# A change to a kernel

A Trainium2 kernel in raw Bass. Each change is traced through the code before it is run; then its result is given, and at the end why.

## The inputs

From the reference program:

~~~python
kernel_name = 'mk_cond_seq_d2_seqx_r8_b1f871'
~~~

The reference program's inputs, by name, type and shape:

~~~text
x: float32 [2, 512, 128]
cond_1024: float32 [2, 128]
L0_cond_norm1_w: float32 [128]
L0_cond_film1_w: float32 [128, 256]
L0_cond_film1_b: float32 [256]
L0_cond_q_w: float32 [128, 128]
L0_cond_q_b: float32 [128]
L0_cond_k_w: float32 [128, 128]
L0_cond_k_b: float32 [128]
L0_cond_v_w: float32 [128, 128]
L0_cond_v_b: float32 [128]
L0_cond_proj_w: float32 [128, 128]
L0_cond_proj_b: float32 [128]
L0_cond_norm2_w: float32 [128]
L0_cond_film2_w: float32 [128, 256]
L0_cond_film2_b: float32 [256]
L0_cond_mlp_w1: float32 [128, 512]
L0_cond_mlp_b1: float32 [512]
L0_cond_mlp_w2: float32 [512, 128]
L0_cond_mlp_b2: float32 [128]
L1_cond_W_ada: float32 [128, 128]
L1_cond_b_ada: float32 [128]
L1_cond_ln1_g: float32 [128]
L1_cond_ln1_b: float32 [128]
L1_cond_Wqkv: float32 [3072, 128]
L1_cond_qn_g: float32 [64]
L1_cond_qn_b: float32 [64]
L1_cond_kn_g: float32 [64]
L1_cond_kn_b: float32 [64]
L1_cond_Wout: float32 [128, 1024]
L1_cond_mlp_g: float32 [128]
L1_cond_mlp_b: float32 [128]
L1_cond_Wgate: float32 [8, 128]
L1_cond_fc1s: float32 [8, 512, 128]
L1_cond_b1s: float32 [8, 512]
L1_cond_fc2s: float32 [8, 128, 512]
L1_cond_b2s: float32 [8, 128]
~~~

## The kernel

This version passes the check below. Parts that the changes do not touch are left out, as marked.

~~~python
from contextlib import ExitStack
import concourse.bass as bass
from concourse import mybir
P = 128
F32 = mybir.dt.float32
F32R = mybir.dt.float32r
BF16 = mybir.dt.bfloat16
I32 = mybir.dt.int32
ALU = mybir.AluOpType
ACT = mybir.ActivationFunctionType
AX = mybir.AxisListType.X
BYTES = {F32: 4, F32R: 4, BF16: 2, I32: 4}
# ... lines 13 to 25 left out
def film_attention_then_expert_choice(
# ... lines 27 to 30 left out
    B, N, D = x.shape
    TOK = B * N
    TC = TOK // P
    NC = N // P
    HD = qn_g.shape[0]
# ... lines 36 to 40 left out
    E, DD, _ = fc1s.shape
    CAP = TOK // E
    DC = DD // P
    UNITS = H * B
# ... lines 45 to 52 left out
    assert D == P and CAP == P and B == 2 and NC == 4 and HD == 64 and HC == DC == 4 and E == 8
    ctx = ExitStack()
    with ctx:
        class Area:
            def __init__(self, start):
                self.at = start
            def __call__(self, name, shape, dt=F32):
                size = BYTES[dt]
                for n in shape[1:]:
                    size *= n
                t = nc.alloc_sbuf_tensor_at(name, shape, dt, offset=self.at)
                self.at += (size + 31) // 32 * 32
                return t
        def sem(name):
            return ctx.enter_context(nc.semaphore(name))
        pair0 = ctx.enter_context(nc.psum_tensor("pair0", [P, 2, 512], F32))
        bank = [pair0[:, 0, :], pair0[:, 1, :]]
        bank += [ctx.enter_context(nc.psum_tensor(f"bank{i}", [P, 512], F32)) for i in range(2, 6)]
        pair = ctx.enter_context(nc.psum_tensor("pair", [P, 2, 512], F32))
        bank += [pair[:, 0, :], pair[:, 1, :]]
        keep = Area((nc.sbuf_base + 31) // 32 * 32)
        ident = keep("ident", [P, P])
# ... lines 75 to 81 left out
        affine = keep("affine", [P, 3, 2, B])
        silu = keep("silu", [P, 3, B])
        x_att = keep("x_att", [P, TC, D])
# ... lines 85 to 91 left out
        area_start = keep.at
        early = Area(area_start)
        x_in = early("x_in", [P, TC, D])
        h_T = early("h_T", [P, TOK])
        h_hi = early("h_hi", [P, TOK], F32R)
        h_lo = early("h_lo", [P, TOK], F32R)
# ... lines 98 to 101 left out
        qT0 = early("qT0", [P, TOK])
        kT0 = early("kT0", [P, TOK])
        v0 = early("v0", [P, TC, D])
        oT0 = early("oT0", [P, TOK])
        u0 = Area(mlp_start)("u0", [P, HC, TOK])
        x_mid = early("x_mid", [P, TC, D])
        p0 = early("p0", [P, 2, N])
# ... lines 109 to 127 left out
        experts = Area(fc_start)
# ... lines 129 to 131 left out
        fc2_T = experts("fc2_T", [P, E, DC, D])
        b2_all = experts("b2_all", [P, E, D])
        loop = Area(max(early.at, experts.at))
        wqkv_raw = Area(loop.at)("wqkv_raw", [P, WC, D])
# ... lines 136 to 139 left out
        qk_sq = loop("qk_sq", [P, NC, 2, HD])
        qk_ss = loop("qk_ss", [P, NC, 2])
        qk_ms = loop("qk_ms", [P, NC, 2])
        qk_rstd = loop("qk_rstd", [P, NC, 2])
        qk_n = loop("qk_n", [P, 2, NC, 2, HD])
        v_new = loop("v_new", [P, 2, NC, D])
        v_s = loop("v_s", [P, PER, NC, D])
        kq32 = loop("kq32", [P, 2, N // 2])
        q_s = loop("q_s", [P, 2, 2, N], F32R)
        k_s = loop("k_s", [P, 2, 2, N], F32R)
        k_low = loop("k_low", [P, 2, 2, N], F32R)
        negmax = loop("negmax", [P, 4])
        probs = loop("probs", [P, 2, N])
        probs_T = loop("probs_T", [P, 2, NC, P])
        row_sum = loop("row_sum", [P, 2, NC])
        o_rec = loop("o_rec", [P, NC])
        moe = Area(loop2_start)
        moe2 = Area(w_start)
        onehot = moe("onehot", [P, TC, E, CAP], F32R)
        onehot_T = moe("onehot_T", [P, E, TOK], F32R)
        tn = moe2("tn", [P, TC, D])
        tn_hi = moe2("tn_hi", [P, TC, D], F32R)
# ... lines 162 to 172 stand in the diff
        gate_x = moe("gate_x", [P, TC, E])
        gate_m = moe("gate_m", [P, 2, TC])
        gate_r = moe("gate_r", [P, TC, E, 2], F32R)
        at_least = moe("at_least", [P, TC, CANDS, E], BF16)
        above = moe("above", [P, TC, E], BF16)
        ties = moe("ties", [P, TC, E], BF16)
        taken = moe("taken", [P, TC, E], BF16)
        rank = moe("rank", [P, TC, E])
        slot_of = moe("slot_of", [P, TC, E])
        need = moe("need", [P, E])
        thr = moe("thr", [P, E], I32)
        digit = moe("digit", [P, E], I32)
        cand = moe("cand", [P, CANDS, E], I32)
        next_offset = moe("next_offset", [P, CANDS, E], I32)
        hit = moe("hit", [P, CANDS, E])
        next_base = moe("next_base", [P, CANDS, E], I32)
        offset = moe("offset", [P, 2, CANDS, E])
        w_rows = Area(area_start + 20 * E * D)("w_rows", [E, 2, N])
        w_slot = moe("w_slot", [P, E])
        early_in, late_in, film1_in, film2_in, wada_in, x_loaded, qkv_in, bcast_in, mlp_in, wqkv_in, wout_in, fc_in = (
            sem(n) for n in ("early_in", "late_in", "film1_in", "film2_in", "wada_in", "x_loaded", "qkv_in", "bcast_in", "mlp_in",
                             "wqkv_in", "wout_in", "fc_in"))
        proj_in = sem("proj_in")
        consts = sem("consts")
        act_step, dve_step, pool_step = sem("act_step"), sem("dve_step"), sem("pool_step")
        cols_T, cols_ready, cond_exp, silu_ready, film1_done, ada_done, affine_ready = (
            sem(n) for n in ("cols_T", "cols_ready", "cond_exp", "silu_ready", "film1_done",
                             "ada_done", "affine_ready"))
        norm_in, norm_sq, norm_ss, norm_rstd, norm_done, norm_T, h_act, h_dve, h_split = (
            sem(n) for n in ("norm_in", "norm_sq", "norm_ss", "norm_rstd", "norm_done", "norm_T",
                             "h_act", "h_dve", "h_split"))
        xpb_ready, xmb_ready = sem("xpb_ready"), sem("xmb_ready")
        qkv0_done, q0_ready, k0_ready, v0_ready = (
            sem(n) for n in ("qkv0_done", "q0_ready", "k0_ready", "v0_ready"))
        s0_done, max0_done, exp0_done, p0_ready, pT0_done, pT0_copied, o0_done, o0_copied, proj0_done, mid_ready = (
            sem(n) for n in ("s0_done", "max0_done", "exp0_done", "p0_ready", "pT0_done", "pT0_copied",
                             "o0_done", "o0_copied", "proj0_done", "mid_ready"))
        u0_done, gelu0_done, y0_done = sem("u0_done"), sem("gelu0_done"), sem("y0_done")
        wT_done, wT_copied, w_summed, w_centred, w_split = (
            sem(n) for n in ("wT_done", "wT_copied", "w_summed", "w_centred", "w_split"))
        qkv_done, sq_done, ss_done, rstd_done, normed, v_taken, v_placed = (
            sem(n) for n in ("qkv_done", "sq_done", "ss_done", "rstd_done", "normed", "v_taken", "v_placed"))
        kqT_done, kq_affine, highs_done, lows_done, q_hi_moved, split_done, o_normed = (
            sem(n) for n in ("kqT_done", "kq_affine", "highs_done", "lows_done", "q_hi_moved", "split_done",
                             "o_normed"))
        o_rec_done = sem("o_rec_done")
        sq_summed = sem("sq_summed")
        scores_done, max_done, exp_done, probsT_done, probs_copied, pv_done = (
            sem(n) for n in ("scores_done", "max_done", "exp_done", "probsT_done", "probs_copied", "pv_done"))
        xaT_done, xaT_act, xaT_dve, logits_done, logits_sub, gate_exp, gate_ready = (
            sem(n) for n in ("xaT_done", "xaT_act", "xaT_dve", "logits_done", "logits_sub", "gate_exp",
                             "gate_ready"))
        tn_means, tn_centred, tn_ss, tn_split = (
            sem(n) for n in ("tn_means", "tn_centred", "tn_ss", "tn_split"))
        digit_step, cmp_done, count_done = sem("digit_step"), sem("cmp_done"), sem("count_done")
        masks_ready, ranks_done, taken_ready, slots_done, slots_ready, hot_dve, hot_pool, gate_split = (
            sem(n) for n in ("masks_ready", "ranks_done", "taken_ready", "slots_done", "slots_ready",
                             "hot_dve", "hot_pool", "gate_split"))
        fcT_done, fcT_copied = sem("fcT_done"), sem("fcT_copied")
        xg_done, xg_ready, wslot_done, wslot_ready, hotT_done, hotT_copied = (
# ... lines 233 to 239 stand in the diff
        def in_banks(p):
            two = pair0 if isinstance(p, int) and p == 1 else pair
            return two[:, :, :].rearrange("p a (c w) -> p (a c) w", c=2)
        def piece_at(t, p_in, lo=0, hi=P):
            half = p_in % 2 * (N // 2)
            return t[lo:hi, p_in // 2 % 2, :, half:half + N // 2]
        def group_unused(p, p_in):
            return 4 * (p - 2) if p_in % 2 == 0 else 4 * (p - 3)
        def attended(b):
            return UNITS - (B - 1 - b) * PER // B
        POOL_HEADS = H * 3 // 4
        QK_BANKS, WOUT_BANKS, V_BANKS = 2 * KC // 4, KC // 4, H // 4
        W_BANKS = QK_BANKS + WOUT_BANKS + V_BANKS
        def col(name, i=0):
            return cols[:, ROWS[name][0] + i:ROWS[name][0] + i + 1]
        as_row = lambda v: v.rearrange("(a d) -> a d", d=P)
        late_at = lambda name: ROWS[name][0] - EARLY
        early_loads = [(early_rows[ROWS[name][0]:ROWS[name][0] + ROWS[name][1], :], src) for name, src in (
            ("cond", cond), ("norm1_w", as_row(norm1_w)), ("film1_b", as_row(film1_b)), ("q_b", as_row(q_b)),
            ("k_b", as_row(k_b)))]
        late_loads = [(late_rows[late_at(name):late_at(name) + ROWS[name][1], :], src) for name, src in (
            ("norm2_w", as_row(norm2_w)), ("film2_b", as_row(film2_b)),
# ... lines 262 to 264 left out
        for name, halves in (("kq_g", (kn_g, qn_g)), ("kq_b", (kn_b, qn_b))):
            r = late_at(name)
            for half, v in enumerate(halves):
                late_loads.append((late_rows[r:r + 1, half * HD:half * HD + HD], v.rearrange("(a d) -> a d", a=1)))
        block = ctx.enter_context(nc.Block())
        @block.sync
        def _(sp):
            for dst, src in early_loads:
                sp.dma_start(dst, src).then_inc(early_in, 16)
            sp.dma_start(film1[:, :], film1_w).then_inc(film1_in, 16)
            for t, src in ((wq0, q_w), (wk0, k_w), (wv0, v_w)):
                sp.dma_start(t[:, :], src).then_inc(qkv_in, 16)
            for t, src in ((vb0, v_b), (pb0, proj_b), (mb0, mlp_b2)):
                sp.dma_start(t[:, :], src.rearrange("(a d) -> a d", a=1).to_broadcast([P, D]))\
                  .then_inc(bcast_in, 16)
            sp.dma_start(wada[:, :], W_ada).then_inc(wada_in, 16)
            for dst, src in late_loads:
                sp.dma_start(dst, src).then_inc(late_in, 16)
            sp.dma_start(film2[:, :], film2_w).then_inc(film2_in, 16)
            sp.dma_start(wp0[:, :], proj_w).then_inc(proj_in, 16)
            sp.dma_start(w10[:, :], mlp_w1).then_inc(mlp_in, 16)
            sp.dma_start(w20[:, :, :], mlp_w2.rearrange("(c p) d -> p c d", p=P)).then_inc(mlp_in, 16)
            sp.dma_start(wout[:, :], Wout).then_inc(wout_in, 16)
            sp.dma_start(wgate[:, :], Wgate).then_inc(wout_in, 16)
            sp.wait_ge(qkv_done, 1)
            sp.wait_ge(h_split, 2)
            sp.wait_ge(w_split, 3)
            sp.dma_start(fc1_raw[:, :, :, :], fc1s.rearrange("e (c p) d -> p e c d", p=P)).then_inc(fc_in, 16)
# ... lines 293 to 299 stand in the diff
        @block.gpsimd
        def _(pool):
            steps = [0]
            def link(ins):
                steps[0] += 1
                ins.then_inc(pool_step, 1)
                pool.wait_ge(pool_step, steps[0])
            link(pool.memset(ident[:, :], 0.0))
            pool.affine_select(out=ident[:, :], in_=ident[:, :], compare_op=ALU.not_equal, fill=1.0, base=0,
                               pattern=[[-1, P]], channel_multiplier=1).then_inc(consts, 1)
            pool.memset(minus_half[:, :], -0.5).then_inc(consts, 1)
            link(pool.memset(ones_bf[:, :], 1.0))
            pool.affine_select(out=before_bf[:, :], in_=ones_bf[:, :], compare_op=ALU.is_gt, fill=0.0, base=0,
                               pattern=[[1, P]], channel_multiplier=-1).then_inc(consts, 1)
            pool.iota(iota_row[:, :], [[1, P]], base=0, channel_multiplier=0,
                      allow_small_or_imprecise_dtypes=True).then_inc(consts, 1)
            pool.wait_ge(consts, 4)
            link(pool.memset(k_low[HD:P, :, :, :].bitcast(F32), 0.0))
            pool.wait_ge(consts, 2)
            def norm_scale(k, b, eps):
                pool.wait_ge(norm_ss, 2 * k + b + 1)
                at = slice(b * NC, b * NC + NC)
                link(pool.tensor_scalar(meansq[:, at], sumsq[:, at], 1.0 / D, eps, ALU.mult, ALU.add))
# ... lines 323 to 329 left out
            pool.tensor_tensor(x_in[:, :, :], x_in[:, :, :], bias(pb0), ALU.add).then_inc(xpb_ready, 1)
# ... lines 331 to 333 left out
            pool.tensor_tensor(x_mid[:, :, :], x_mid[:, :, :], bias(mb0), ALU.add).then_inc(xmb_ready, 1)
            pool.wait_ge(w_summed, 1)
            for t in range(2):
                at = slice(t * HD, t * HD + HD)
                last = pool.tensor_tensor(w_all[:, :, at], w_all[:, :, at],
                                          spread(wmean[:, :, t], [P, H, HD]), ALU.add)
            last.then_inc(w_centred, 1)
            pool.wait_ge(w_centred, 2)
            def weights_low(lo, hi):
                pool.tensor_tensor(w_lo[:, lo:hi, :], w_all[:, lo:hi, :], w_hi[:, lo:hi, :].bitcast(F32),
                                   ALU.subtract).then_inc(w_split, 1)
# ... lines 345 to 355 left out
            def piece_low(p, p_in, scales_before):
# ... lines 357 to 359 left out
                for lo, dst in ((HD, q_s), (0, k_low)):
                    hi = lo + HD
                    pool.tensor_tensor(piece_at(dst, p_in, lo, hi), kq32[lo:hi, :, :],
                                       piece_at(k_s, p_in, lo, hi).bitcast(F32), ALU.subtract)\
# ... lines 364 to 380 left out
            for b in range(B):
                at = slice(b * NC, b * NC + NC)
                pool.wait_ge(tn_means, NC * (b + 1))
                pool.tensor_tensor(tn[:, at, :], x_att[:, at, :], spread(centre[:, at], [P, NC, D]), ALU.add)\
                    .then_inc(tn_centred, 1)
            pool.wait_ge(tn_ss, TC)
            link(pool.tensor_scalar(meansq[:, :], sumsq[:, :], 1.0 / D, EPS1, ALU.mult, ALU.add))
            link(pool.tensor_tensor(rstd[:, :], meansq[:, :], minus_half[:, :], ALU.pow))
            link(pool.tensor_tensor(tn[:, :, :], tn[:, :, :], spread(rstd[:, :], [P, TC, D]), ALU.mult))
            link(pool.tensor_copy(tn_hi[:, :, :], tn[:, :, :]))
            pool.tensor_tensor(tn_lo[:, :, :], tn[:, :, :], tn_hi[:, :, :].bitcast(F32), ALU.subtract)\
# ... lines 392 to 399 left out
        def _(act):
# ... lines 401 to 409 left out
            act.activation(silu[:, 0, :], cols[:, 0:B], ACT.Exp, scale=-1.0).then_inc(cond_exp, 1)
            def into_h(k):
# ... lines 412 to 414 left out
                act.activation(h_T[:, 0:N], bank[1][:, :], ACT.Identity, bias=affine[:, k, 1, 0:1],
                               scale=affine[:, k, 0, 0:1]).then_inc(h_act, 1)
            into_h(0)
            for b in range(B):
                act.wait_ge(qkv0_done, 3 * b + 2)
                act.activation(kT0[:, b * N:b * N + N], bank[5 + b][:, :], ACT.Identity, bias=col("k_b"))\
                   .then_inc(k0_ready, 1)
            def turned0(g):
                act.wait_ge(pT0_done, g + 1)
                wait(act, o0_done, g - 1)
                act.activation(pT0[:, g % 2, :, :].rearrange("p c n -> p (c n)"), bank[3 + g % 2][:, :],
                               ACT.Copy).then_inc(pT0_copied, 1)
# ... lines 427 to 435 left out
            for b in range(B):
                act.wait_ge(mid_ready, b + 1)
                square(x_mid, b)
            def copy_weights(n):
                act.wait_ge(wT_done, n + 1)
                src = bank[5 + n % 3]
                if n < QK_BANKS:
                    t, h0 = (1, 0)[n * 4 // KC], n * 8 % H
                    act.activation(w_all[:, h0:h0 + 8, t * HD:t * HD + HD],
                                   src[:, :].rearrange("p (h d) -> p h d", d=HD), ACT.Copy)\
                       .then_inc(wT_copied, 1)
                elif n < QK_BANKS + WOUT_BANKS:
                    m = n - QK_BANKS
                    act.activation(wout_T[:, 4 * m:4 * m + 4, :].rearrange("p c d -> p (c d)"), src[:, :],
                                   ACT.Copy).then_inc(wT_copied, 1)
                else:
# ... lines 452 to 454 left out
                    act.activation(heads[:, m % 2, :, :],
                                   src[:, :].rearrange("p (h d) -> p h d", d=D), ACT.Copy)\
# ... lines 457 to 460 left out
            for n in range(B * HC):
                b, c = n // HC, n % HC
                act.wait_ge(u0_done, n + 1)
                act.activation(u0[:, c, b * N:b * N + N], bank[3 + n % 2][:, :], ACT.Gelu,
# ... lines 465 to 467 left out
                if n == V_BANKS:
                    act.wait_ge(wT_done, W_BANKS + 1)
                    act.activation(wgate_T[:, :], bank[6][:, 0:E], ACT.Copy).then_inc(wT_copied, 1)
# ... lines 471 to 477 left out
            def piece_in(p, p_in):
# ... lines 479 to 484 left out
                act.activation(v_new[:, p_in % 2, :, :], qkv[:, :, 2 * HD:2 * HD + D], ACT.Copy)\
                   .then_inc(v_taken, 1)
            def piece_place(p, p_in):
# ... lines 488 to 490 left out
                act.activation(v_s[:, heads:heads + 2, chunks:chunks + 2, :],
                               v_new[:, p_in % 2, :, :].rearrange("p (c h) d -> p h c d", h=2), ACT.Copy)\
# ... lines 493 to 505 left out
            def copy_probs(g, c):
                wait(act, probsT_done, g + 1)
                wait(act, pv_done, g - 1)
                act.activation(probs_T[:, c % 2, :, :].rearrange("p c n -> p (c n)"), bank[2 + c % 2][:, :],
                               ACT.Copy).then_inc(probs_copied, 1)
# ... lines 511 to 537 left out
            for b in range(B):
                act.wait_ge(o_normed, attended(b))
                for t in range(b * NC, b * NC + NC):
                    act.activation(tn_sq[:, t, :], x_att[:, t, :], ACT.Identity, scale=-1.0 / D,
                                   accum_out=centre[:, t:t + 1]).then_inc(tn_means, 1)
                if b == 0:
                    act.wait_ge(xaT_done, 1)
                    act.activation(xa_T[:, 0:N], bank[6], ACT.Copy).then_inc(xaT_act, 1)
# ... lines 546 to 551 left out
                act.activation(tn_sq[:, t, :], tn[:, t, :], ACT.Square, accum_out=sumsq[:, t:t + 1])\
                   .then_inc(tn_ss, 1)
            for n in range(2 * E):
                act.wait_ge(fcT_done, n + 1)
                dst = fc1_T[:, n, :] if n < E else fc2_T[:, n - E, :, :].rearrange("p c d -> p (c d)")
                act.activation(dst, bank[1 + n % 4][:, :], ACT.Copy).then_inc(fcT_copied, 1)
            for c in range(TC):
                if c == TC - 1:
                    for q in range(2):
                        act.wait_ge(xg_done, q + 1)
                        act.activation(xg[:, 4 * q:4 * q + 4, :].rearrange("p e n -> p (e n)"),
                                       bank[1 + q][:, :], ACT.Identity, bias=col("mlp_b"),
                                       scale=col("mlp_g")).then_inc(xg_ready, 1)
                for q in range(2):
                    act.wait_ge(hotT_done, 2 * c + q + 1)
                    act.activation(onehot_T[:, 4 * q:4 * q + 4, c * P:c * P + P],
                                   bank[5 + q][:, :].rearrange("p (e n) -> p e n", e=4), ACT.Copy)\
                       .then_inc(hotT_copied, 1)
            for e in range(E):
                act.wait_ge(fc1_done, e + 1)
                wait(act, fc2_done, e - 1)
                for c in range(DC):
# ... lines 574 to 581 stand in the diff
            def link(ins):
                steps[0] += 1
                ins.then_inc(dve_step, 1)
                dve.wait_ge(dve_step, steps[0])
            def sum_squares(k, b):
                dve.wait_ge(norm_sq, 2 * k + b + 1)
                at = slice(b * NC, b * NC + NC)
                dve.tensor_reduce(sumsq[:, at], sq0[:, at, :], AX, ALU.add).then_inc(norm_ss, 1)
            def scaled(k, b, src):
                dve.wait_ge(norm_rstd, 2 * k + b + 1)
                at = slice(b * NC, b * NC + NC)
                dve.tensor_tensor(xn[:, at, :], src[:, at, :], spread(rstd[:, at], [P, NC, D]), ALU.mult)\
                   .then_inc(norm_done, 1)
            def into_h(k):
                dve.wait_ge(norm_T, 2 * k + 2)
                dve.tensor_scalar(h_T[:, N:TOK], bank[2][:, :], affine[:, k, 0, 1:2], affine[:, k, 1, 1:2],
                                  ALU.mult, ALU.add).then_inc(h_dve, 1)
            sum_squares(0, 0)
            sum_squares(0, 1)
            dve.wait_ge(cols_T, 1)
            dve.tensor_copy(cols[:, 0:EARLY], bank[0][:, 0:EARLY]).then_inc(cols_ready, 1)
            dve.wait_ge(cond_exp, 1)
            link(dve.tensor_scalar(silu[:, 0, :], silu[:, 0, :], 1.0, None, ALU.add))
            link(dve.reciprocal(silu[:, 1, :], silu[:, 0, :]))
            dve.tensor_tensor(silu[:, 2, :], silu[:, 1, :], cols[:, 0:B], ALU.mult).then_inc(silu_ready, 1)
            scaled(0, 0, x_in)
            def film_affine(k, film, fb, w):
                link(dve.tensor_scalar(affine[:, k, 0, :], film[:, 0:B], col(fb), 1.0, ALU.add, ALU.add))
                dve.tensor_scalar(affine[:, k, 0, :], affine[:, k, 0, :], col(w), None, ALU.mult)
                link(dve.tensor_scalar(affine[:, k, 1, :], film[:, B:2 * B], col(fb, 1), None, ALU.add))
# ... lines 612 to 615 left out
            def late_cols():
                dve.wait_ge(cols_T, 2)
                link(dve.tensor_copy(cols[:, EARLY:NROWS], bank[0][:, 0:NROWS - EARLY]))
                r = ROWS["kq_g"][0]
                dve.tensor_scalar(cols[HD:P, r:r + 2], cols[HD:P, r:r + 2], float(HD) ** -0.5, None, ALU.mult)
                dve.tensor_copy(wada_T[:, :], bank[0][:, P:2 * P]).then_inc(cols_ready, 1)
            def late_affine():
                dve.wait_ge(ada_done, 1)
                film_affine(1, bank[0], "film2_b", "norm2_w")
                for b in range(B):
                    dve.tensor_copy(affine[:, 2, 0, b:b + 1], col("ln1_g"))
                link(dve.tensor_scalar(affine[:, 2, 1, :], bank[0][:, 8:8 + B], col("b_ada"), col("ln1_b"),
                                       ALU.add, ALU.add))
# ... lines 629 to 631 left out
            for b in range(B):
                dve.wait_ge(qkv0_done, 3 * b + 1)
                dve.tensor_scalar(qT0[:, b * N:b * N + N], bank[3 + b][:, :], col("q_b"), float(D) ** -0.5,
                                  ALU.add, ALU.mult).then_inc(q0_ready, 1)
                dve.wait_ge(qkv0_done, 3 * b + 3)
                dve.tensor_tensor(v0[:, b * NC:b * NC + NC, :],
                                  bank[(7, 0)[b]][:, :].rearrange("p (c d) -> p c d", d=D),
                                  vb0[:, :].unsqueeze(1).to_broadcast([P, NC, D]), ALU.add).then_inc(v0_ready, 1)
            def attended0(b):
                dve.wait_ge(o0_done, NC * (b + 1))
                dve.tensor_copy(oT0[:, b * N:b * N + N], bank[5 + b][:, :]).then_inc(o0_copied, 1)
            def batch_out0(b):
                dve.wait_ge(proj0_done, b + 1)
                dve.wait_ge(xpb_ready, 1)
                dve.tensor_tensor(x_mid[:, b * NC:b * NC + NC, :], x_in[:, b * NC:b * NC + NC, :],
                                  bank[(7, 0)[b]][:, :].rearrange("p (c d) -> p c d", d=D), ALU.add)\
                   .then_inc(mid_ready, 1)
            for g in range(TC + 1):
# ... lines 650 to 653 left out
                if g:
                    k = g - 1
                    dve.wait_ge(exp0_done, k + 1)
                    link(dve.reciprocal(soft0[:, k, 2:3], soft0[:, k, 1:2]))
                    dve.tensor_scalar(p0[:, k % 2, :], p0[:, k % 2, :], soft0[:, k, 2:3], None, ALU.mult)\
# ... lines 659 to 675 left out
            link(dve.tensor_reduce(wmean[:, :, :],
                                   w_all[:, :, 0:2 * HD].rearrange("p h (t d) -> p h t d", d=HD), AX, ALU.add, negate=True))
            dve.tensor_scalar(wmean[:, :, :], wmean[:, :, :], 1.0 / HD, None, ALU.mult).then_inc(w_summed, 1)
# ... lines 679 to 681 left out
            def block_out(b):
                at = slice(b * NC, b * NC + NC)
                dve.wait_ge(y0_done, b + 1)
                dve.wait_ge(xmb_ready, 1)
                link(dve.tensor_tensor(x_att[:, at, :], x_mid[:, at, :],
                                       bank[(7, 0)[b]][:, :].rearrange("p (c d) -> p c d", d=D), ALU.add))
                link(dve.tensor_reduce(centre[:, at], x_att[:, at, :], AX, ALU.add, negate=True))
                link(dve.tensor_scalar(centre[:, at], centre[:, at], 1.0 / D, None, ALU.mult))
                dve.tensor_tensor(xn[:, at, :], x_att[:, at, :], spread(centre[:, at], [P, NC, D]), ALU.add)\
                   .then_inc(norm_in, 1)
            def split_h(b):
                at = slice(b * N, b * N + N)
                dve.wait_ge((h_act, h_dve)[b], 3)
                link(dve.tensor_copy(h_hi[:, at], h_T[:, at]))
                dve.tensor_tensor(h_lo[:, at], h_T[:, at], h_hi[:, at].bitcast(F32), ALU.subtract)\
# ... lines 697 to 699 left out
            rest = slice(POOL_HEADS, H)
            dve.wait_ge(w_centred, 2)
            dve.tensor_tensor(w_lo[:, rest, :], w_all[:, rest, :], w_hi[:, rest, :].bitcast(F32),
                              ALU.subtract).then_inc(w_split, 1)
# ... lines 704 to 707 left out
            def piece_ss(p):
                wait(dve, sq_done, p + 1)
                dve.tensor_reduce(qk_ss[:, :, :], qk_sq[:, :, :, :], AX, ALU.add).then_inc(sq_summed, 1)
                wait(dve, sq_summed, p + 1)
                wait(dve, rstd_done, p)
                dve.tensor_scalar(qk_ms[:, :, :], qk_ss[:, :, :], 1.0 / HD, EPS1, ALU.mult, ALU.add)\
                   .then_inc(ss_done, 1)
            def piece_norm(p, p_in):
# ... lines 716 to 718 left out
                dve.tensor_tensor(qk_n[:, p_in % 2, :, :, :],
                                  in_banks(p)[:, :, 0:2 * HD].rearrange("p c (t d) -> p c t d", d=HD),
                                  spread(qk_rstd[:, :, :], [P, NC, 2, HD]), ALU.mult).then_inc(normed, 1)
# ... lines 722 to 737 left out
            def unit_out(u, slot, b):
# ... lines 739 to 743 left out
                for c in range(NC):
                    at = x_att[:, b * NC + c, :]
                    last = dve.scalar_tensor_tensor(out=at, in0=o[:, c, :], scalar=o_rec[:, c:c + 1], in1=at,
                                                    op0=ALU.mult, op1=ALU.add)
# ... lines 748 to 781 left out
            unit_out(UNITS - 1, 1, B - 1)
# ... lines 783 to 789 left out
            dve.tensor_copy(xa_T[:, N:TOK], bank[6]).then_inc(xaT_dve, 1)
            logits = bank[7][:, 0:TC * E].rearrange("p (c e) -> p c e", e=E)
            dve.wait_ge(logits_done, 1)
            link(dve.tensor_reduce(gate_m[:, 0, :], logits, AX, ALU.max))
            dve.tensor_tensor(gate_x[:, :, :], logits, spread(gate_m[:, 0, :], [P, TC, E]), ALU.subtract)\
               .then_inc(logits_sub, 1)
            dve.wait_ge(gate_exp, 1)
            link(dve.tensor_reduce(gate_m[:, 0, :], gate_x[:, :, :], AX, ALU.add))
            link(dve.reciprocal(gate_m[:, 1, :], gate_m[:, 0, :]))
            link(dve.tensor_tensor(gate[:, :, :], gate_x[:, :, :], spread(gate_m[:, 1, :], [P, TC, E]), ALU.mult))
# ... lines 800 to 802 left out
            def settle(n, slot):
                done = INITS + OPS * n
                dve.wait_ge(digit_step, done - 1)
                for half in range(2):
                    at = slice(half * NC, half * NC + NC)
# ... lines 808 to 811 left out
                dve.tensor_scalar(next_offset[:, :, :], offset[:, slot, :, :], 1.0 / (1 << DIGIT), None,
                                  ALU.mult).then_inc(digit_step, 1)
                dve.tensor_scalar(offset[:, 1 - slot, :, :], offset[:, slot, :, :], 1.0 / (1 << DIGIT), None,
                                  ALU.mult).then_inc(digit_step, 1)
# ... lines 816 to 820 left out
                dve.scalar_tensor_tensor(out=hit[:, :, :], in0=counts, scalar=CAP - 0.5,
                                         in1=offset[:, slot, 0:1, :].to_broadcast([P, CANDS, E]),
                                         op0=ALU.is_ge, op1=ALU.mult).then_inc(digit_step, 1)
                dve.wait_ge(digit_step, done + 4)
                with nc.allow_low_precision(reason="whole numbers, at most 7 times a power of two"):
                    dve.tensor_reduce(digit[:, :], hit[:, :, :].rearrange("p c e -> p e c"), AX, ALU.add)\
# ... lines 827 to 840 left out
            link(dve.tensor_copy(gate_r[:, :, :, 0], gate[:, :, :]))
            dve.tensor_tensor(gate_r[:, :, :, 1], gate[:, :, :], gate_r[:, :, :, 0].bitcast(F32), ALU.subtract)\
               .then_inc(gate_split, 1)
            dve.wait_ge(ranks_done, 1)
            link(dve.tensor_scalar(need[:, :], bank[0][:, 0:E], -1.0, float(CAP), ALU.mult, ALU.add))
            ranks = bank[0][:, 64:64 + TC * E].rearrange("p (c e) -> p c e", e=E)
            link(dve.tensor_tensor(rank[:, :, :], ranks, over(need[:, :]), ALU.is_lt))
            link(dve.tensor_tensor(rank[:, :, :], rank[:, :, :], ties[:, :, :], ALU.mult))
            dve.tensor_tensor(taken[:, :, :], rank[:, :, :], above[:, :, :], ALU.add).then_inc(taken_ready, 1)
            dve.wait_ge(taken_ready, 1)
            dve.wait_ge(slots_done, 1)
            slots = bank[0][:, 128:128 + TC * E].rearrange("p (c e) -> p c e", e=E)
            link(dve.scalar_tensor_tensor(out=slot_of[:, :, :].rearrange("p c e -> p (c e)"),
                                          in0=bank[0][:, 128:128 + TC * E], scalar=-NOWHERE,
                                          in1=taken[:, :, :].rearrange("p c e -> p (c e)"),
                                          op0=ALU.add, op1=ALU.mult))
            dve.tensor_scalar(slot_of[:, :, :], slot_of[:, :, :], NOWHERE, None, ALU.add).then_inc(slots_ready, 1)
            dve.wait_ge(slots_ready, 1)
            for c in range(TC // 4 * 3):
                for e in range(E):
                    last = dve.tensor_scalar(onehot[:, c, e, :], iota_row[:, :], slot_of[:, c, e:e + 1], None,
                                             ALU.is_equal)
# ... lines 863 to 895 stand in the diff
            def turn4(dst, srcs):
                for n, s in enumerate(srcs):
                    last = pe.transpose(dst[:, n * P:n * P + P], s, ident[:, :])
                return last
            pe.wait_ge(consts, 1)
            pe.wait_ge(early_in, 16 * len(early_loads))
            pe.transpose(bank[0][:, 0:EARLY], early_rows[:, :], ident[0:EARLY, 0:EARLY]).then_inc(cols_T, 1)
            pe.wait_ge(cols_ready, 1)
            pe.wait_ge(film1_in, 16)
            def film_products(dst, w):
                for part in range(2):
                    last = pe.matmul(dst[:, B * part:B * part + B], w[:, part * D:part * D + D],
                                     cols[:, 0:B], start=True, stop=True)
                return last
            film_products(bank[4], film1).then_inc(film1_done, 1)
            def late_turns():
                pe.wait_ge(late_in, 16 * len(late_loads))
                pe.wait_ge(wada_in, 16)
                pe.wait_ge(v0_ready, 2)
                pe.transpose(bank[0][:, 0:NROWS - EARLY], late_rows[:, :],
                             ident[0:NROWS - EARLY, 0:NROWS - EARLY])
                pe.transpose(bank[0][:, P:2 * P], wada[:, :], ident[:, :]).then_inc(cols_T, 1)
            def late_products():
# ... lines 919 to 922 left out
                pe.matmul(bank[0][:, 8:8 + B], wada_T[:, :], silu[:, 2, :], start=True, stop=True)\
                  .then_inc(ada_done, 1)
            def turn_norm(k, b):
                pe.wait_ge(norm_done, 2 * k + b + 1)
                turn4(bank[1 + b], [xn[:, b * NC + c, :] for c in range(NC)]).then_inc(norm_T, 1)
# ... lines 928 to 932 left out
            for b in range(B):
                hb = h_T[:, b * N:b * N + N]
# ... lines 935 to 943 left out
            def scores0(g):
# ... lines 945 to 948 left out
                pe.matmul(bank[1 + g % 2][:, :], qT0[:, g * P:g * P + P], kT0[:, b * N:b * N + N],
                          start=True, stop=True).then_inc(s0_done, 1)
            def turn0(g):
# ... lines 952 to 955 left out
                turn4(bank[3 + g % 2], [p0[:, g % 2, c * P:c * P + P] for c in range(NC)]).then_inc(pT0_done, 1)
# ... lines 957 to 991 left out
            def make_weights(n):
                wait(pe, wT_copied, n - 2)
                dst = bank[5 + n % 3]
                if n < QK_BANKS:
                    last = turn4(dst, [wqkv_raw[:, 4 * n + c, :] for c in range(4)])
                elif n < QK_BANKS + WOUT_BANKS:
                    at = (n - QK_BANKS) * 4
                    last = turn4(dst, [wout[:, (at + c) * P:(at + c + 1) * P] for c in range(4)])
                else:
                    if n == QK_BANKS + WOUT_BANKS:
                        pe.wait_ge(wT_copied, QK_BANKS + WOUT_BANKS)
                    for k in range(4):
                        m = n - QK_BANKS - WOUT_BANKS
                        h = m // 2 * 8 + 2 * k + m % 2
                        part = slice(h % 2 * HD, h % 2 * HD + HD)
                        last = pe.matmul(dst[:, k * D:k * D + D], wqkv_raw[part, 2 * KC + h // 2, :],
                                         wout_T[part, h // 2, :], start=True, stop=True)
# ... lines 1009 to 1015 left out
            def up0(n):
# ... lines 1017 to 1020 left out
                pe.matmul(bank[3 + n % 2][:, :], w10[:, c * P:c * P + P], h_T[:, b * N:b * N + N],
# ... lines 1022 to 1037 left out
            pe.transpose(bank[6][:, 0:E], wgate[:, :], ident[0:E, 0:E]).then_inc(wT_done, 1)
# ... lines 1039 to 1046 left out
            def project(p, p_in, head):
# ... lines 1048 to 1050 left out
                for c in range(2):
                    at = (p_in // 2 % 2 * NC + p_in % 2 * 2 + c) * P
                    for n, (h_part, w_part) in enumerate(((h_hi, w_hi), (h_hi, w_lo), (h_lo, w_hi))):
# ... lines 1054 to 1057 left out
            def turn_piece(p, p_in):
                wait(pe, normed, p + 1)
                wait(pe, kq_affine, p)
                turn4(bank[5], [qk_n[:, p_in % 2, 2 * c + h, :, :].rearrange("p t d -> p (t d)")
                                for h in range(2) for c in range(2)]).then_inc(kqT_done, 1)
            def scores(g, u, c, j):
# ... lines 1064 to 1066 left out
                at, slot, h = slice(c * P, c * P + P), j // 2, j % 2
# ... lines 1068 to 1070 left out
            def turn_probs(g, c):
                wait(pe, exp_done, g + 1)
                wait(pe, probs_copied, g - 1)
                turn4(bank[2 + c % 2], [probs[:, c % 2, k * P:k * P + P] for k in range(NC)])\
# ... lines 1075 to 1117 left out
            def turn_tokens(b):
# ... lines 1119 to 1121 left out
                turn4(bank[6], [x_att[:, b * NC + c, :] for c in range(NC)]).then_inc(xaT_done, 1)
# ... lines 1123 to 1133 left out
            def turn_experts(n):
# ... lines 1135 to 1137 left out
                turn4(bank[1 + n % 4], src).then_inc(fcT_done, 1)
# ... lines 1139 to 1150 left out
            def before(at, mask, done):
                flat = lambda lo, hi: bank[0][:, at + lo * E:at + hi * E]
                pe.matmul(flat(0, TC), before_bf[:, :], mask[:, :, :].rearrange("p c e -> p (c e)"),
                          start=True, stop=False, skip_group_check=True)
                for c in range(TC - 1):
                    last = pe.matmul(flat(c + 1, TC).rearrange("p (c e) -> p c e", e=E), ones_bf[:, :],
                                     mask[:, c, :].unsqueeze(1).to_broadcast([P, TC - 1 - c, E]),
                                     start=False, stop=(c == TC - 2), skip_group_check=True)
# ... lines 1159 to 1163 left out
            pe.wait_ge(taken_ready, 1)
            before(128, taken, slots_done)
            pe.wait_ge(tn_split, 1)
            pe.wait_ge(fcT_copied, 2 * E)
            for c in range(TC):
                if c < TC // 4 * 3:
                    pe.wait_ge(hot_dve, c + 1)
                else:
                    pe.wait_ge(hot_pool, c + 1 - TC // 4 * 3)
                for q in range(2):
                    for n, part in enumerate((tn_hi, tn_lo)):
                        last = pe.matmul(bank[1 + q][:, :], part[:, c, :],
                                         onehot[:, c, 4 * q:4 * q + 4, :].rearrange("p e n -> p (e n)"),
                                         start=(c == 0 and n == 0), stop=(c == TC - 1 and n == 1))
                    if c == TC - 1:
                        last.then_inc(xg_done, 1)
                for q in range(2):
                    if c:
                        pe.wait_ge(hotT_copied, 2 * c - 1 + q)
                    turn4(bank[5 + q], [onehot[:, c, 4 * q + e, :].bitcast(F32) for e in range(4)])\
                        .then_inc(hotT_done, 1)
            pe.wait_ge(gate_split, 1)
# ... lines 1186 to 1192 stand in the diff
                if c == TC - 1:
                    last.then_inc(w_rows_done, 1)
            def turn_weights(q):
# ... lines 1196 to 1202 stand in the diff
                    pe.wait_ge(xg_ready, 2)
                wait(pe, gelu_done, e - 1)
                for c in range(DC):
                    last = pe.matmul(bank[1 + e % 2][:, c * CAP:c * CAP + CAP], fc1_T[:, e, c * P:c * P + P],
                                     xg[:, e, :], start=True, stop=True)
                last.then_inc(fc1_done, 1)
# ... lines 1209 to 1227 stand in the diff
            slot_weights(0, range(TC // 2, TC))
            for e in range(E):
                if e + 1 < E:
                    up(e + 1)
# ... lines 1232 to 1249 stand in the diff
        'W_ada', 'b_ada', 'ln1_g', 'ln1_b', 'Wqkv', 'qn_g', 'qn_b', 'kn_g', 'kn_b', 'Wout', 'mlp_g', 'mlp_b',
        'Wgate', 'fc1s', 'b1s', 'fc2s', 'b2s')]
def kernel(**inputs):
    import numpy as np
    import concourse.bacc as bacc
    from concourse.bass_utils import run_bass_kernel_spmd
    nc = bacc.Bacc("TRN2", target_bir_lowering=False, num_devices=1)
    arrays, args = {}, []
    for name in _INS:
        a = np.ascontiguousarray(inputs[name])
        arrays[f"in_{name}_dram"] = a
        args.append(nc.dram_tensor(f"in_{name}_dram", a.shape, mybir.dt.from_np(a.dtype),
                                   kind="ExternalInput").ap())
    args.append(nc.dram_tensor("out_dram", inputs["x"].shape, F32, kind="ExternalOutput").ap())
    film_attention_then_expert_choice(nc, *args)
    r = run_bass_kernel_spmd(nc, [arrays], core_ids=[0])
    return r.results[0]["out_dram"]
~~~

## The check

Each version is built for the chip and then run in the instruction-level simulator with its race detector on. The run must end, and the outputs must be finite and agree with the reference within bounds. A version can fail by a data race, a semaphore race, a deadlock, NaN or inf, wrong values, a read of memory that it has not written, or a refusal by the build. The simulator fills memory that was never written with NaN and refuses most reads of bytes that still belong to an earlier tile.

## Change 1, to the kernel above

~~~diff
--- before.py
+++ after.py
@@ -162,11 +162,9 @@
         tn_lo = moe2("tn_lo", [P, TC, D], F32R)
         xa_T = moe2("xa_T", [P, TOK])
         tn_sq = moe2("tn_sq", [P, TC, D])
-        y_hi = Area(area_start)("y_hi", [P, E, D], F32R)
-        y_lo = Area(area_start + 4 * E * D)("y_lo", [P, E, D], F32R)
+        y_parts = Area(area_start)("y_parts", [P, E, 2, D], F32R)
         y_sum = Area(area_start + 8 * E * D)("y_sum", [P, 2, D])
         final = Area(area_start + 12 * E * D)("final", [P, TC, D])
-        sum_T = Area(area_start + 16 * E * D)("sum_T", [P, TOK])
         xg = moe("xg", [P, E, CAP])
         ug = moe("ug", [P, 2, DC, CAP])
         gate = moe("gate", [P, TC, E])
@@ -233,7 +231,7 @@
             sem(n) for n in ("xg_done", "xg_ready", "wslot_done", "wslot_ready", "hotT_done",
                              "hotT_copied"))
         w_rows_done, w_rows_copied = sem("w_rows_done"), sem("w_rows_copied")
-        sum_copied, sumT_done = sem("sum_copied"), sem("sumT_done")
+        high_added = sem("high_added")
         fc1_done, gelu_done, fc2_done, y_ready, sum_done, final_ready, stored = (
             sem(n) for n in ("fc1_done", "gelu_done", "fc2_done", "y_ready", "sum_done", "final_ready",
                              "stored"))
@@ -293,7 +291,7 @@
             sp.dma_start(fc2_raw[:, :, :], fc2s.rearrange("e d h -> d e h")).then_inc(fc_in, 16)
             sp.dma_start(b2_all[:, :, :], b2s.unsqueeze(0).to_broadcast([P, E, D])).then_inc(fc_in, 16)
             for half in range(2):
-                sp.wait_ge(final_ready, half + 1)
+                sp.wait_ge(final_ready, NC // 2 * (half + 1))
                 sp.dma_start(out[half].rearrange("(c p) d -> p c d", p=P),
                              final[:, half * NC:half * NC + NC, :]).then_inc(stored, 16)
             sp.wait_ge(stored, 32)
@@ -574,8 +572,6 @@
                     last = act.activation(ug[:, e % 2, c, :], bank[1 + e % 2][:, c * CAP:c * CAP + CAP],
                                           ACT.Gelu_apprx_tanh, bias=col("b1s", e * DC + c))
                 last.then_inc(gelu_done, 1)
-            act.wait_ge(sum_done, 1)
-            act.activation(sum_T[:, 0:N], bank[7], ACT.Copy).then_inc(sum_copied, 1)
         @block.vector
         def _(dve):
             steps = [0]
@@ -863,33 +859,34 @@
                 last.then_inc(hot_dve, 1)
             def copy_weights(q):
                 dve.wait_ge(w_rows_done, q + 1)
-                dve.tensor_copy(w_rows[:, q, :], bank[7 - q][0:E, :]).then_inc(w_rows_copied, 1)
+                dve.tensor_copy(w_rows[:, q, :], bank[7][0:E, :]).then_inc(w_rows_copied, 1)
             def join_weights(q):
                 at = 256 + E * E // 2 * q
                 dve.wait_ge(wslot_done, q + 1)
                 dve.tensor_reduce(w_slot[:, E // 2 * q:E // 2 * (q + 1)],
-                                  bank[0][:, at:at + E // 2 * (E + 2)].rearrange("p (e k) -> p e k", k=E + 2)[:, :, 0:2],
+                                  bank[(4, 0)[q]][:, at:at + E // 2 * (E + 2)].rearrange("p (e k) -> p e k", k=E + 2)[:, :, 0:2],
                                   AX, ALU.add).then_inc(wslot_ready, 1)
                 dve.wait_ge(wslot_ready, q + 1)
             copy_weights(0)
             for e in range(E):
-                if e % (E // 2) == 0:
-                    join_weights(e // (E // 2))
+                if e in (0, 3):
+                    join_weights(min(e, 1))
                 dve.wait_ge(fc2_done, e + 1)
-                link(dve.tensor_tensor(y_sum[:, e % 2, :], b2_all[:, e, :], bank[3 + e % 2][:, 0:D], ALU.add))
-                link(dve.tensor_scalar(y_hi[:, e, :], y_sum[:, e % 2, :], w_slot[:, e:e + 1], None, ALU.mult))
-                dve.scalar_tensor_tensor(out=y_lo[:, e, :], in0=y_sum[:, e % 2, :], scalar=w_slot[:, e:e + 1],
-                                         in1=y_hi[:, e, :].bitcast(F32), op0=ALU.mult, op1=ALU.subtract)\
+                link(dve.tensor_tensor(y_sum[:, e % 2, :], b2_all[:, e, :], bank[(3, 0)[e % 2]][:, 0:D], ALU.add))
+                link(dve.tensor_scalar(y_parts[:, e, 0, :], y_sum[:, e % 2, :], w_slot[:, e:e + 1], None, ALU.mult))
+                dve.scalar_tensor_tensor(out=y_parts[:, e, 1, :], in0=y_sum[:, e % 2, :], scalar=w_slot[:, e:e + 1],
+                                         in1=y_parts[:, e, 0, :].bitcast(F32), op0=ALU.mult, op1=ALU.subtract)\
                    .then_inc(y_ready, 1)
-                if e == 1:
+                if e == 0:
                     copy_weights(1)
-            dve.wait_ge(sum_done, 2)
-            dve.wait_ge(sum_copied, 1)
-            dve.tensor_copy(sum_T[:, N:TOK], bank[5][:, :]).then_inc(sum_copied, 1)
-            for half in range(2):
-                dve.wait_ge(sumT_done, half + 1)
-                dve.tensor_tensor(final[:, half * NC:half * NC + NC, :], x_att[:, half * NC:half * NC + NC, :],
-                                  bank[1 + half][:, :].rearrange("p (c d) -> p c d", d=D), ALU.add)\
+            for n in range(TC // 2):
+                two = slice(2 * n, 2 * n + 2)
+                sums = bank[4 + n][:, :].rearrange("p (c k d) -> p c k d", k=2, d=D)
+                dve.wait_ge(sum_done, n + 1)
+                dve.tensor_tensor(final[:, two, :], x_att[:, two, :], sums[:, :, 0, :], ALU.add)\
+                   .then_inc(high_added, 1)
+                dve.wait_ge(high_added, n + 1)
+                dve.tensor_tensor(final[:, two, :], final[:, two, :], sums[:, :, 1, :], ALU.add)\
                    .then_inc(final_ready, 1)
         @block.tensor
         def _(pe):
@@ -1186,7 +1183,7 @@
             pe.wait_ge(slots_ready, 1)
             def slot_weights(q, chunks):
                 for c in chunks:
-                    last = pe.matmul(bank[7 - q][0:E, :],
+                    last = pe.matmul(bank[7][0:E, :],
                                      gate_r[:, c, 4 * q:4 * q + 4, :].rearrange("p e n -> p (e n)"),
                                      onehot[:, c, 4 * q:4 * q + 4, :].rearrange("p e n -> p (e n)"),
                                      start=(c == 0), stop=(c == TC - 1))
@@ -1196,7 +1193,7 @@
                 pe.wait_ge(w_rows_copied, q + 1)
                 for e in range(E // 2):
                     at = 256 + E * (E // 2 * q + e)
-                    last = pe.transpose(bank[0][:, at:at + E], w_rows[:, q, e * CAP:e * CAP + CAP], ident[0:E, 0:E])
+                    last = pe.transpose(bank[(4, 0)[q]][:, at:at + E], w_rows[:, q, e * CAP:e * CAP + CAP], ident[0:E, 0:E])
                 last.then_inc(wslot_done, 1)
             def up(e):
                 if e < 2:
@@ -1209,19 +1206,24 @@
             def down(e):
                 pe.wait_ge(gelu_done, e + 1)
                 wait(pe, y_ready, e - 1)
+                if e == 3:
+                    pe.wait_ge(wslot_ready, 2)
                 for c in range(DC):
-                    last = pe.matmul(bank[3 + e % 2][:, 0:D], ug[:, e % 2, c, :], fc2_T[:, e, c, :],
+                    last = pe.matmul(bank[(3, 0)[e % 2]][:, 0:D], ug[:, e % 2, c, :], fc2_T[:, e, c, :],
                                      start=(c == 0), stop=(c == DC - 1))
                 last.then_inc(fc2_done, 1)
             def scatter(e):
                 if e == 0:
                     pe.wait_ge(hotT_copied, 2 * TC)
+                    pe.wait_ge(w_rows_copied, 2)
                 pe.wait_ge(y_ready, e + 1)
-                for b, dst in enumerate((bank[7], bank[5])):
-                    for n, part in enumerate((y_hi, y_lo)):
-                        last = pe.matmul(dst[:, :], part[:, e, :], onehot_T[:, e, b * N:b * N + N],
-                                         start=(e == 0 and n == 0), stop=(e == E - 1 and n == 1))
-                    if e == E - 1:
+                for t in range(TC):
+                    last = pe.matmul(bank[4 + t // 2][:, t % 2 * 2 * D:(t % 2 + 1) * 2 * D],
+                                     onehot_T[:, e, t * P:t * P + P],
+                                     y_parts[:, e, :, :].rearrange("p k d -> p (k d)"),
+                                     start=(e == 0 and t % 2 == 0), stop=(e == E - 1 and t % 2 == 1),
+                                     skip_group_check=True)
+                    if e == E - 1 and t % 2:
                         last.then_inc(sum_done, 1)
             slot_weights(0, range(TC // 2))
             up(0)
@@ -1232,18 +1234,12 @@
                 down(e)
                 if e == 0:
                     turn_weights(0)
-                if e == 1:
-                    pe.wait_ge(hotT_copied, 2 * TC)
                     slot_weights(1, range(TC))
-                if e == 3:
-                    turn_weights(1)
                 if e:
                     scatter(e - 1)
+                if e == 2:
+                    turn_weights(1)
             scatter(E - 1)
-            for b in range(B):
-                pe.wait_ge(sum_copied, b + 1)
-                turn4(bank[1 + b], [sum_T[:, (b * NC + c) * P:(b * NC + c + 1) * P] for c in range(NC)])\
-                    .then_inc(sumT_done, 1)
 _INS = ['x', 'cond_1024'] + ['L0_cond_' + n for n in (
     'norm1_w', 'film1_w', 'film1_b', 'q_w', 'q_b', 'k_w', 'k_b', 'v_w', 'v_b', 'proj_w', 'proj_b', 'norm2_w',
     'film2_w', 'film2_b', 'mlp_w1', 'mlp_b1', 'mlp_w2', 'mlp_b2')] + ['L1_cond_' + n for n in (
~~~

### Trace

**Step 1. The hunks in order.**
- Allocation: `y_hi`, `y_lo` become `y_parts` [P, 8, 2, 128] F32R at `area_start`. `sum_T` goes.
- Semaphores: `high_added` replaces `sum_copied`, `sumT_done`.
- Sync: store waits become `final_ready` 2 and 4.
- Scalar: the copy from bank 7 into `sum_T` goes.
- Vector: `copy_weights` reads bank 7 for both q. `join_weights` reads bank 4 (q=0) or 0 (q=1), the second at e=3. `y_sum` reads banks 3/0. `copy_weights(1)` moves to e=0. The final adds read banks 4..7.
- Tensor: `slot_weights` uses bank 7. `turn_weights` uses bank 4/0. `down` uses 3/0, with a new wait `wslot_ready` 2 at e=3. `scatter` writes banks 4..7 with `onehot_T` stationary and `y_parts` moving. `slot_weights(1)` moves to e=0, `turn_weights(1)` to e=2 after `scatter(1)`. The closing transposes go.

**Step 2. Memory.** `y_parts` takes 8·2·128·4 = 8192 bytes, so it ends at 8·E·D = 8192, where `y_sum` starts. `y_sum` is 1024 bytes and ends at 9216. `final` spans 12288..16384, `w_rows` 20480..24576. Nothing overlaps, and the same span was already held by the two old buffers. No printed line still uses a removed name.

**Step 3. Shape and meaning of the new product.** `down` yields [slot, D], so `y_parts[slot, e, k, d]` has slots on partitions. The stationary slice is `onehot_T[slot, e, t*P:t*P+P]`. With lhsT.T @ rhs the output is [token, 256], with columns k·128+d. Both operands are F32R and the output is one half of an fp32 bank. `x_att[:, t, :]` holds token chunk t on partitions, so no transpose is needed. The vector view `(c k d)` gives column c·256 + k·128 + d, matching `t % 2 * 2 * D`.

**Step 4. Do the two halves of a bank destroy one another?** At e=0, t=0 has start=True: bits of all of bank 4 are cleared, columns 0:256 overwritten. t=1 has start=False; its bits are clear, so columns 256:512 are overwritten. At e=1..7 neither half starts, so both add. The Trainium skill's PSUM page gives this as a valid idiom: `first_mm` only on the first matmul of the bank, disjoint columns. Any other start in banks 4..7 after `scatter(0)` would break it. `up` writes 1/2, `down` 3/0, `turn_weights(1)` bank 0, and `slot_weights(1)` ended before `scatter(0)`. None intrudes. The even half never has stop=True, but `skip_group_check=True` is set. `before` likewise leaves most of its region without a stop and is read by the vector engine; stop itself has no hardware effect.

**Step 5. Are banks 4..7 free when `scatter(0)` begins?** Bank 4 held expert transposes, closed by `pe.wait_ge(fcT_copied, 2 * E)`, then the q=0 weights. `join_weights(0)` reads those before `y_ready` 1, and scatter waits for `y_ready` ≥ 1. Banks 5 and 6 held the onehot transposes: `hotT_copied` 16 is waited. Bank 7 held slot weights: `w_rows_copied` 2 is waited. All four are closed.

**Step 6. Bank 7 twice.** `slot_weights(0)` ends with `w_rows_done` 1, and the vector engine copies. `turn_weights(0)` waits for `w_rows_copied` ≥ 1 just before `slot_weights(1, range(TC))` starts in bank 7. Its start at c=0 follows the read. The removed `hotT_copied` wait protected bank 6, which this call no longer touches. `gate_r` and `onehot` were already complete from `gate_split` and the chunk waits.

**Step 7. Bank 0.** Its last earlier readers are `need`, `ranks` and the slots, all before `slots_ready`, which PE waits on before this section.
- `down(1)` writes columns 0:128. The vector reads them at e=1 and raises `y_ready` to 2.
- PE e=2: `scatter(1)` waits for `y_ready` 2, then `turn_weights(1)` writes columns 288..320. The vector engine at e=2 reads bank 3, so there is no conflict.
- Vector e=3: `join_weights(1)` waits for `wslot_done` 2, reads bank 0 from 288, and raises `wslot_ready` to 2.
- PE `down(3)` waits for `wslot_ready` 2 before its start=True in bank 0.
- `down(5)` waits for `y_ready` 4, after the e=3 read; `down(7)` waits for 6.

**Step 8. Bank 3.** `down(0)` follows the expert copies. `down(2)` waits for `y_ready` 1, `down(4)` for 3, `down(6)` for 5. Each covers the previous even read.

**Step 9. Join indices.** `E * E // 2 * q` is 32q, so the views start at 256 and 288 and span 40 columns in steps of 10. The transposes sit at 256 + 8·(4q+e). The diagonal pair of local expert e is at 8e+2e = 10e, and the last column read is 319, which was written. `min(3, 1)` gives q=1. e=3 uses `w_slot[:, 3]` from join 0; e=4 onward uses join 1, which is waited on.

**Step 10. Does any wait cycle form?** PE e=0: `up(1)`, `down(0)`, `turn_weights(0)` (needs vector copy 0, which needs `w_rows_done` 1, already issued), `slot_weights(1)` giving `w_rows_done` 2. Vector e=0: join 0, y 0, copy 1. PE e=1: `up(2)` needs `gelu_done` 1, `down(1)` needs 2, `scatter(0)` needs `y_ready` 1 and `w_rows_copied` 2. PE e=2: `down(2)`, `scatter(1)`, turn 1. Vector e=3 needs `wslot_done` 2, raised in PE e=2 before `down(3)`. At e=4 PE needs only `y_ready` 3 for `down(4)` and 4 for `scatter(3)`. `scatter(7)` needs 8. Scalar waits only on `fc1_done` and `fc2_done`. No cycle.

**Step 11. Tail.** `sum_done` rises at t=1, 3, 5, 7, once per finished bank, so `sum_done` n+1 covers bank 4+n while PE works on a later one. The first add writes `final`, and `high_added` n+1 orders the in-place second add. Each add has one PSUM input. `final_ready` reaches 2 after chunks 0..3 and 4 after 4..7, matching the stores. Later vector writes touch chunks 4..7 during the first store, so they are disjoint.

**Step 12. Vector same-engine hazards.** `y_parts[:, e, 0, :]` is linked before the high part is subtracted. `y_sum[:, 0, :]` is rewritten at e=2, after two linked e=1 operations that follow the e=0 reader. `w_rows` q=1 is its own slice. Nothing is open.

**Step 13. Weighing.** No fault was found. The riskiest new access is the shared bank 0 between `down` and `turn_weights(1)`, closed by `y_ready` 2 in `scatter(1)` and by `if e == 3: pe.wait_ge(wslot_ready, 2)`. The next is the half-bank accumulation, closed by start only at t even and e=0. Some residual doubt lies in the omitted lines. The forecast is a pass.

Verdict before the run: it passes the check (chance of passing: 90 in 100).

### Result

The version passed the check. It also gave the right result on a Trainium2 chip.

## Why change 1 passed

A near version failed with a data race:

~~~text
PsumBankConflict: PSUM bank conflict (core 0): PE WRITE(bank3) and the earlier DVE READ(bank3) both use PSUM bank 3, partitions 0-31, and nothing orders them: the earlier instruction is DVE instruction #732 and engine PE is only synchronized with DVE instructions through #731.
Prior Instruction I-2004 : DVE TensorReduce wait:S[wslot_done]>=1 out=[dt.float32@w_slot_154_set:[[8, 128], [1, 4]]] in=[dt.float32@bank3_set+256:[[512, 128], [10, 4], [1, 2]]] op=AluOpType.add axis=AxisListType.X  update:S[wslot_ready]++1
[cut]
~~~

From that version to this one (the hunks that bear on the fault; 2 others are left out):

~~~diff
--- before.py
+++ after.py
@@ -860,23 +860,23 @@
             def copy_weights(q):
                 dve.wait_ge(w_rows_done, q + 1)
-                dve.tensor_copy(w_rows[:, q, :], bank[(7, 0)[q]][0:E, :]).then_inc(w_rows_copied, 1)
+                dve.tensor_copy(w_rows[:, q, :], bank[7][0:E, :]).then_inc(w_rows_copied, 1)
             def join_weights(q):
                 at = 256 + E * E // 2 * q
                 dve.wait_ge(wslot_done, q + 1)
                 dve.tensor_reduce(w_slot[:, E // 2 * q:E // 2 * (q + 1)],
-                                  bank[3][:, at:at + E // 2 * (E + 2)].rearrange("p (e k) -> p e k", k=E + 2)[:, :, 0:2],
+                                  bank[(4, 0)[q]][:, at:at + E // 2 * (E + 2)].rearrange("p (e k) -> p e k", k=E + 2)[:, :, 0:2],
                                   AX, ALU.add).then_inc(wslot_ready, 1)
                 dve.wait_ge(wslot_ready, q + 1)
             copy_weights(0)
             for e in range(E):
-                if e % (E // 2) == 0:
-                    join_weights(e // (E // 2))
+                if e in (0, 3):
+                    join_weights(min(e, 1))
                 dve.wait_ge(fc2_done, e + 1)
-                link(dve.tensor_tensor(y_sum[:, e % 2, :], b2_all[:, e, :], bank[3][:, e % 2 * D:e % 2 * D + D], ALU.add))
+                link(dve.tensor_tensor(y_sum[:, e % 2, :], b2_all[:, e, :], bank[(3, 0)[e % 2]][:, 0:D], ALU.add))
                 link(dve.tensor_scalar(y_parts[:, e, 0, :], y_sum[:, e % 2, :], w_slot[:, e:e + 1], None, ALU.mult))
                 dve.scalar_tensor_tensor(out=y_parts[:, e, 1, :], in0=y_sum[:, e % 2, :], scalar=w_slot[:, e:e + 1],
                                          in1=y_parts[:, e, 0, :].bitcast(F32), op0=ALU.mult, op1=ALU.subtract)\
                    .then_inc(y_ready, 1)
-                if e == 1:
+                if e == 0:
                     copy_weights(1)
             for n in range(TC // 2):
@@ -1194,5 +1194,5 @@
                 for e in range(E // 2):
                     at = 256 + E * (E // 2 * q + e)
-                    last = pe.transpose(bank[3][:, at:at + E], w_rows[:, q, e * CAP:e * CAP + CAP], ident[0:E, 0:E])
+                    last = pe.transpose(bank[(4, 0)[q]][:, at:at + E], w_rows[:, q, e * CAP:e * CAP + CAP], ident[0:E, 0:E])
                 last.then_inc(wslot_done, 1)
             def up(e):
@@ -1207,6 +1207,8 @@
                 pe.wait_ge(gelu_done, e + 1)
                 wait(pe, y_ready, e - 1)
+                if e == 3:
+                    pe.wait_ge(wslot_ready, 2)
                 for c in range(DC):
-                    last = pe.matmul(bank[3][:, e % 2 * D:e % 2 * D + D], ug[:, e % 2, c, :], fc2_T[:, e, c, :],
+                    last = pe.matmul(bank[(3, 0)[e % 2]][:, 0:D], ug[:, e % 2, c, :], fc2_T[:, e, c, :],
                                      start=(c == 0), stop=(c == DC - 1))
                 last.then_inc(fc2_done, 1)
@@ -1214,4 +1216,5 @@
                 if e == 0:
                     pe.wait_ge(hotT_copied, 2 * TC)
+                    pe.wait_ge(w_rows_copied, 2)
                 pe.wait_ge(y_ready, e + 1)
                 for t in range(TC):
@@ -1219,5 +1222,6 @@
                                      onehot_T[:, e, t * P:t * P + P],
                                      y_parts[:, e, :, :].rearrange("p k d -> p (k d)"),
-                                     start=(e == 0), stop=(e == E - 1), skip_group_check=True)
+                                     start=(e == 0 and t % 2 == 0), stop=(e == E - 1 and t % 2 == 1),
+                                     skip_group_check=True)
                     if e == E - 1 and t % 2:
                         last.then_inc(sum_done, 1)
~~~

The easiest place to break is a weight transpose left in a PSUM bank until the vector engine reduces it. In the near version `turn_weights(0)`, `join_weights(0)` and both `down` outputs used bank 3. `down(1)` waits for `gelu_done` 2, and `wait(pe, y_ready, e - 1)` asks for 0, so neither wait held `down(1)` behind the reduce. The message names that reduce: #732, input `bank3_set+256`, output four columns of `w_slot`, with PE synchronized through #731. The PE write is likely `down(1)`, since the message cuts its id. Its columns are 128 to 255, not those read. The deciding rule is in the message and the Trainium skill's PSUM page: engines are ordered by bank and quadrant, not by address.

Here the q=0 transposes go to bank 4, whose next writer, `scatter(0)`, waits for `y_ready` 1, raised after the reduce. `down(1)` goes to bank 0. The q=1 transposes share bank 0, and `pe.wait_ge(wslot_ready, 2)` holds `down(3)` behind their reduce; `y_ready` 2 would not.

The near version also had `start=(e == 0)` for every t. By the skill page's zero-region rule, the second half's start clears the first half's bits, so e=1 would overwrite its e=0 part (not run, as the race came first). `start=(e == 0 and t % 2 == 0)` prevents that.

The trace in hindsight. The forecast was right. Steps 5 and 7 decided it, closing bank 4 by `y_ready` 1 and bank 0 by `wslot_ready` 2; step 4 closed the half-bank accumulation. Step 10 is false in "At e=4 PE needs only `y_ready` 3 for `down(4)` and 4 for `scatter(3)`": `down(4)` also waits for `gelu_done` 5. The scalar engine raises that after `fc1_done` 5, issued earlier by `up(4)`, so no cycle follows. The claims about earlier readers of bank 0 in step 7 rest partly on left-out lines. The clean run and the right chip result settle the doubt over those lines for these inputs.

To carry over. When PSUM banks are reassigned, list for each bank every write after a vector read and find the wait that covers that read, even where the columns differ. For two accumulations open at once in one bank and quadrant, check that only the first matmul there starts.
